# A change to a kernel

A Trainium2 kernel in raw Bass. Each change is traced through the code before it is run; then its result is given, and at the end why.

## The inputs

The reference program's inputs, by name, type and shape:

~~~text
x: float32 [3125, 128]
src: int32 [103125]
dst: int32 [103125]
edge_attr_64: float32 [103125, 64]
L0_gnn_W1: float32 [128, 128]
L0_gnn_b1: float32 [128]
L0_gnn_W2: float32 [128, 128]
L0_gnn_b2: float32 [128]
L1_gnn_W: float32 [128, 128]
L1_gnn_att: float32 [4, 32]
L2_gnn_gamma: float32 [128]
L2_gnn_beta: float32 [128]
L2_gnn_Wl: float32 [128, 256]
L2_gnn_bl: float32 [256]
L2_gnn_Wr: float32 [128, 256]
L2_gnn_br: float32 [256]
L2_gnn_att: float32 [2, 128]
L2_gnn_res_W: float32 [128, 128]
L2_gnn_bias: float32 [128]
L3_gnn_k2f_W: float32 [64, 128]
L3_gnn_Wi: float32 [128, 128]
L3_gnn_bi: float32 [128]
L3_gnn_Wj: float32 [128, 128]
L3_gnn_bj: float32 [128]
L3_gnn_res_int_W1: float32 [3, 128, 128]
L3_gnn_res_int_b1: float32 [3, 128]
L3_gnn_res_int_W2: float32 [3, 128, 128]
L3_gnn_res_int_b2: float32 [3, 128]
L3_gnn_dense_W: float32 [128, 128]
L3_gnn_dense_b: float32 [128]
L3_gnn_u: float32 [128]
L3_gnn_res_at_W1: float32 [2, 128, 128]
L3_gnn_res_at_b1: float32 [2, 128]
L3_gnn_res_at_W2: float32 [2, 128, 128]
L3_gnn_res_at_b2: float32 [2, 128]
~~~

## The kernel

This version passes the check below. Parts that the changes do not touch are left out, as marked.

~~~python
import math
from contextlib import ExitStack
import numpy as np
import concourse.bass as bass
from concourse import mybir
ALU = mybir.AluOpType
ACT = mybir.ActivationFunctionType
AX = mybir.AxisListType
F32 = mybir.dt.float32
I32 = mybir.dt.int32
BF16 = mybir.dt.bfloat16
FP16 = mybir.dt.float16
P = 128
F = 128
WIN = 20
PARTS = 3
# ... lines 17 to 30 left out
CHUNK = 512
BANKS = 8
GROUP = 24
BATCH = 4
MERGED = 8
# ... lines 36 to 46 left out
def over_tiles(eng, tiles, stages, head=1, ring=RING):
# ... lines 48 to 62 left out
def wait_count(eng, sem, count):
    if not isinstance(count, int) or count > 0:
        eng.wait_ge(sem, count)
# ... lines 66 to 70 left out
        self.tiles = ins["src_flat"].shape[0]
# ... lines 72 to 76 left out
        self.heads, self.stride, self.cells = heads, stride, heads * stride
# ... lines 78 to 88 left out
    def sem(self, name):
        s = self.ctx.enter_context(self.nc.semaphore(f"{self.name}_{name}"))
        self.sems.append(s)
        return s
# ... lines 93 to 125 left out
    k.fab = k.sb("fm_ab", [P, 2, N])
    k.fa, k.fb = k.fab[:, 0, :], k.fab[:, 1, :]
    k.acc = k.sb("acc", [P, 2, N])
# ... lines 129 to 134 left out
    k.cells = B * WIN
# ... lines 136 to 141 left out
    k.first = k.sb("first", [P, T])
# ... lines 143 to 150 left out
    k.small = k.sb("small", [P, 16])
# ... lines 152 to 163 left out
    k.weight_sum = k.sb("weight_sum", [P, T])
# ... lines 165 to 175 left out
    k.half = k.sb("half", [P, 1])
# ... lines 177 to 208 left out
    k.factor = k.edge_rows[0][0:k.soft1.cells, 0:T]
# ... lines 210 to 271 left out
            def _(sp):
                with nc.allow_non_contiguous_dma(reason="first destinations"):
                    for dst, src in edges:
                        sp.dma_start(dst[:, :], src).then_inc(loaded, 16)
                sp.wait_ge(loaded, 16 * len(edges))
# ... lines 277 to 369 left out
def place_windows(k):
    nc, T = k.nc, k.tiles
    with Stage(k, "windows") as st:
        placed, local = st.sem("placed"), st.sem("local")
        with st.block() as block:
            @block.vector
            def _(dve):
                dve.tensor_scalar(k.base[:, :], k.first[:, :], k.win_off[:, 0:1], None, ALU.add).then_inc(placed, 1)
# ... lines 378 to 398 left out
def place(k, dve, lo):
    dve.tensor_scalar(k.base[:, :], k.first[:, :], k.win_off[:, 0:1], None, ALU.add).then_inc(lo.placed, 1)
# ... lines 401 to 407 left out
def turn_locals(k, pe, lo):
    pe.wait_ge(lo.local, 1)
    for b, at, n in local_blocks(k):
        pe.transpose(k.bank[b][0:n, 0:P], k.local[:, at:at + n], k.ident[:, :]).then_inc(lo.turned, 1)
def copy_locals(k, act, lo):
    for b, at, n in local_blocks(k):
        act.wait_ge(lo.turned, b + 1)
        act.copy(local_copies(k)[0:n, at:at + P], k.bank[b][0:n, 0:P]).then_inc(lo.copied, 1)
def store_locals(k, sp, lo):
    flat = k.local_rows.rearrange("t (j e) -> (t j) e", e=P)
    for b, at, n in local_blocks(k):
        sp.wait_ge(lo.copied, b + 1)
        sp.dma_start(flat[at:at + n, :], local_copies(k)[0:n, at:at + P]).then_inc(lo.stored, 16)
    sp.wait_ge(lo.stored, 16 * len(local_blocks(k)))
def choose_passes(k, n_edges):
# ... lines 423 to 425 left out
    with Stage(k, "choice") as st:
        counted, summed, step = st.sem("counted"), st.sem("summed"), st.sem("step")
        with st.block() as block:
            @block.vector
            def _(dve):
                dve.tensor_reduce(k.small[:, 0:1], k.member[:, :], AX.X, ALU.add).then_inc(counted, 1)
# ... lines 432 to 442 left out
            def _(pe):
                pe.wait_ge(counted, 1)
                pe.matmul(k.bank[0][:, 0:1], k.ones[:, :], k.small[:, 0:1], start=True,
                          stop=True).then_inc(summed, 1)
# ... lines 447 to 454 left out
            def _(dve):
                dve.memset(k.win_off[:, :], 0.0)
def chunks(n):
    return [(c, min(c + CHUNK, n)) for c in range(0, n, CHUNK)]
def product_stage(k, name, count, product, engine, take):
    with Stage(k, name) as st:
        ready, taken = st.sem("product_ready"), st.sem("product_taken")
        with st.block() as block:
            @block.tensor
            def _(pe):
                for c in range(count):
                    wait_count(pe, taken, c + 1 - BANKS)
                    product(pe, c, k.bank[c % BANKS]).then_inc(ready, 1)
            def taker(eng):
                for c in range(count):
                    eng.wait_ge(ready, c + 1)
                    take(eng, c, k.bank[c % BANKS]).then_inc(taken, 1)
            if engine == "scalar":
                @block.scalar
                def _(act):
                    taker(act)
            else:
                @block.vector
                def _(dve):
                    taker(dve)
def add_to_nodes(k, name, src, dst):
    def product(pe, c, bank):
        lo, hi = chunks(k.n_nodes)[c]
# ... lines 483 to 486 left out
        lo, hi = chunks(k.n_nodes)[c]
# ... lines 488 to 494 left out
def project(k, name, src, jobs, clears=(), residual=None, late=(), fetch=()):
# ... lines 496 to 499 left out
    U, S = len(units), RING
# ... lines 501 to 513 left out
    def piece(u):
        size = PARTS * CHUNK
# ... lines 516 to 631 left out
            def _(act):
                for g in range(G):
                    act.copy(cut(parts[0], g), cut(rows, g)).then_inc(rounded[0], 1)
                for c in range(1, PARTS):
                    for g in range(G):
                        act.wait_ge(left[c - 1], g + 1)
                        act.copy(cut(parts[c], g), cut(rest, g)).then_inc(rounded[c], 1)
            @block.vector
            def _(dve):
                for c in range(PARTS - 1):
                    for g in range(G):
                        dve.wait_ge(rounded[c], g + 1)
                        if c > 0:
                            dve.wait_ge(left[c - 1], g + 1)
                        dve.tensor_tensor(cut(rest, g), cut(rows if c == 0 else rest, g), cut(parts[c], g),
                                          ALU.subtract).then_inc(left[c], 1)
def normalise(k, name, src, dst, relu=False, weigh=None, turned=None, func=None, scale=1.0, bias=0.0, total=None):
# ... lines 649 to 659 left out
    with Stage(k, name) as st:
        counted, step, varied, rooted = st.sem("counted"), st.sem("step"), st.sem("varied"), st.sem("rooted")
# ... lines 662 to 665 left out
        with st.block() as block:
            @block.vector
            def _(dve):
                def cut_part(g):
                    at = span(g)
# ... lines 671 to 702 left out
                else:
                    for g in vector_parts:
                        at = span(g)
# ... lines 706 to 710 left out
            def _(act):
# ... lines 712 to 715 left out
                for g in by_scalar:
                    at = span(g)
# ... lines 718 to 730 left out
            def _(pool):
                if relu:
                    pool.wait_ge(inverted, 1 if weigh is None else 2)
                    for n, g in enumerate(pooled):
                        at = span(g)
                        pool.wait_ge(cut, n + 1)
                        pool.tensor_tensor(dst[:, at, :], dst[:, at, :], inverse[:, at].unsqueeze(2).to_broadcast(
                            [P, at.stop - at.start, F]), ALU.mult).then_inc(pool_normed, 1)
# ... lines 739 to 743 left out
            def _(pe):
                if turned is not None:
                    for g in range(G):
                        at = span(g)
# ... lines 748 to 765 left out
def gather_sems(st, ring=RING):
# ... lines 767 to 777 left out
def count_degrees(k):
# ... lines 779 to 795 left out
    with Stage(k, "deg") as st:
        step, digits, high_ready, low_ready, counted = (st.sem("step"), st.sem("digits"), st.sem("high_ready"),
                                                        st.sem("low_ready"), st.sem("counted"))
# ... lines 799 to 802 left out
        with st.block() as block:
            @block.gpsimd
            def _(pool):
                pool.memset(k.fa[:, :], 0.0).then_inc(cleared, 1)
# ... lines 807 to 839 left out
            def _(pe):
                def counts(t):
                    pe.wait_ge(high_ready, t.t + 1)
                    pe.wait_ge(low_ready, t.t + 1)
                    for c in range(COUNT):
                        first = isinstance(t.t, int) and t.t == 0 and c == 0
# ... lines 846 to 853 left out
            def _(act):
                act.wait_ge(counted, steps)
                act.activation(found, k.bank[0][0:highs, 0:DIGIT], ACT.Sqrt, bias=k.ones[0:highs, 0:1],
                               scale=1.0).then_inc(rooted, 1)
            @block.sync
            def _(sp):
# ... lines 860 to 864 left out
                for table in k.sums:
                    sp.dma_start(table[0:k.n_nodes, :].rearrange("(b p) f -> p b f", p=P),
                                 k.fa[:, :].rearrange("p (b f) -> p b f", f=F)).then_inc(zeroed, 16)
                    sp.dma_start(table[k.n_nodes:k.n_nodes + P, :], k.fa[:, 0:F]).then_inc(zeroed, 16)
# ... lines 869 to 878 left out
        self.g, self.pair, self.par, self.size = g, pair, par, size
        self.t = g * GROUP
def over_groups(eng, tiles, lags, body):
# ... lines 882 to 898 left out
        step = st.sem("step")
        with st.block() as block:
            @block.vector
            def _(dve):
                dve.scalar_tensor_tensor(out=k.cell, in0=k.local[:, :], scalar=1.0, in1=k.src_high,
                                         op0=ALU.add, op1=ALU.add).then_inc(step, 1)
                dve.wait_ge(step, 1)
                dve.tensor_tensor(k.cell, k.cell, k.member[:, :], ALU.mult).then_inc(step, 1)
                dve.wait_ge(step, 2)
                dve.tensor_scalar(k.cell, k.cell, -1.0, None, ALU.add)
def split_sources(k):
    with Stage(k, "digits") as st:
        step = st.sem("step")
# ... lines 912 to 940 left out
def window_bases(k, eng, t, n):
    return k.nc.values_load_multi_w_load_instructions(
        k.base_i[0:1, bass.ds(t, n)], engines=[eng.engine], min_val=0, max_val=k.n_nodes - WIN,
        skip_runtime_bounds_check_because="the bases are limited to the nodes")[1]
# ... lines 945 to 953 left out
def keep_block_sums(k, act, summed, added, kept, g):
    act.wait_ge(summed, g.g + 1)
    wait_count(act, added, g.t - GROUP)
    act.copy(kept_sums(k, g), k.bank[4 + g.par][:, 0:g.size * WIN]).then_inc(kept, 1)
def add_windows(k, pool, kept, adds_begun, added, g):
    pool.wait_ge(kept, g.g + 1)
    pool.sem_inc(adds_begun, 1)
    for lo in range(0, g.size, BATCH):
        n = min(BATCH, g.size - lo)
        for i, at in enumerate(window_bases(k, pool, g.t + lo, n)):
            wait_count(pool, added, g.t + lo + i)
            a = k.acc[:, 0, bass.ds(at, WIN)]
            pool.tensor_tensor(a, a, kept_sums(k, g)[:, (lo + i) * WIN:(lo + i + 1) * WIN],
                               ALU.add).then_inc(added, 1)
def build_counts(k, parts):
    def one_pass():
        count_cells(k)
        with Stage(k, "build") as st:
            hot_ready, counted, evicted = st.sem("hot_ready"), st.sem("counted"), st.sem("evicted")
            summed, kept, adds_begun, added = st.sem("summed"), st.sem("kept"), st.sem("adds_begun"), st.sem("added")
# ... lines 974 to 976 left out
            with st.block() as block:
                @block.vector
                def _(dve):
                    def hots(now):
                        if now is None:
                            return
                        for i in range(now.size):
                            wait_count(dve, counted, now.t + i + 1 - RING)
                            cell_one_hots(k, dve, i % RING, now.t + i, 1).then_inc(hot_ready, 1)
                    over_groups(dve, k.tiles, (0,), hots)
                @block.gpsimd
                def _(pool):
                    def adds(now):
                        if now is not None:
                            add_windows(k, pool, kept, adds_begun, added, now)
                    over_groups(pool, k.tiles, (0,), adds)
                    pool.wait_ge(added, k.tiles)
                @block.tensor
                def _(pe):
                    def counts_and_sums(now, past):
                        if past is not None:
                            wait_count(pe, kept, past.g - 1)
                        for i in range(GROUP):
# ... lines 1000 to 1004 left out
                            if past is not None:
                                if i == 0:
                                    pe.wait_ge(evicted, past.t + past.size)
# ... lines 1008 to 1047 left out
                def _(sp):
                    def store(now):
                        if now is None:
                            return
                        sp.wait_ge(evicted, now.t + now.size)
                        sp.dma_start(k.all_counts[bass.ds(now.t, now.size), :, :].rearrange("t p c -> p t c"),
                                     k.counts[now.par][:, 0:now.size, :]).then_inc(stored[now.par], 16)
# ... lines 1055 to 1065 left out
            def _(dve):
                with dve.Fori(0, k.rebuild) as t:
                    dve.wait_ge(free, t + 1)
                    cell_one_hots(k, dve, 0, t).then_inc(hot_ready, 1)
            @block.tensor
            def _(pe):
                with pe.Fori(0, k.rebuild) as t:
                    pe.wait_ge(hot_ready, t + 1)
                    cell_counts(k, pe, 0, k.bank[0]).then_inc(counted, 1)
            @block.scalar
            def _(act):
                with act.Fori(0, k.rebuild) as t:
                    act.wait_ge(counted, t + 1)
                    act.copy(k.counts[0][:, 0, :], k.bank[0][:, 0:k.cells]).then_inc(evicted, 1)
            @block.sync
            def _(sp):
                sp.sem_inc(free, 1)
                with sp.Fori(0, k.rebuild) as t:
                    sp.wait_ge(evicted, t + 1)
                    sp.dma_start(k.all_counts[bass.ds(t, 1), :, :].rearrange("t p c -> (t p) c"),
                                 k.counts[0][:, 0, :]).then_inc(stored, 16)
                    sp.wait_ge(stored, t * 16 + 16)
                    sp.sem_inc(free, 1)
def sum_counted(k, parts):
    def one_pass():
        count_cells(k)
        rebuild_counts(k)
        with Stage(k, "counted") as st:
            loaded = [st.sem(f"loaded{i}") for i in range(2)]
            summed, kept, adds_begun, added = st.sem("summed"), st.sem("kept"), st.sem("adds_begun"), st.sem("added")
            with st.block() as block:
                @block.sync
                def _(sp):
                    def load(now):
                        if now is None:
                            return
                        wait_count(sp, summed, now.g - 1)
                        sp.dma_start(k.counts[now.par][:, 0:now.size, :],
                                     k.all_counts[bass.ds(now.t, now.size), :, :].rearrange("t p c -> p t c")
                                     ).then_inc(loaded[now.par], 16)
                    over_groups(sp, k.tiles, (0,), load)
                @block.tensor
                def _(pe):
                    def sums(now):
                        if now is None:
                            return
                        pe.wait_ge(loaded[now.par], (now.pair + 1) * 16)
                        wait_count(pe, kept, now.g - 1)
                        for b in range(k.blocks):
                            mm = block_sums(k, pe, parts, now, b)
                        mm.then_inc(summed, 1)
                    over_groups(pe, k.tiles, (0,), sums)
                @block.scalar
                def _(act):
                    def keep(now):
                        if now is not None:
                            keep_block_sums(k, act, summed, added, kept, now)
                    over_groups(act, k.tiles, (0,), keep)
                @block.gpsimd
                def _(pool):
                    def adds(now):
                        if now is not None:
                            add_windows(k, pool, kept, adds_begun, added, now)
                    over_groups(pool, k.tiles, (0,), adds)
                    pool.wait_ge(added, k.tiles)
# ... lines 1131 to 1133 left out
def load_pair(k, sp, table, ends, pairs, windows, dst_loaded, win_loaded, pair):
# ... lines 1135 to 1138 left out
    for i, at in enumerate(ends):
        slot = 2 * pair.slot + i
        sp.dma_start(windows[slot][0:WROWS, 0:width],
                     table[bass.ds(at, WIN), :, :].rearrange("n c f -> (n c) f")).then_inc(win_loaded[slot], 16)
def load_window(k, sp, table, at, dst_loaded, win_loaded, t):
    width = table.shape[2]
    sp.dma_start(k.dst_row[t.slot][0:HROWS, :],
                 k.local_rows[bass.ds(t.t, 1), :].to_broadcast([HROWS, TILE])).then_inc(dst_loaded[t.slot], 16)
    sp.dma_start(k.window[t.slot][0:WROWS, 0:width],
                 table[bass.ds(at, WIN), :, :].rearrange("n c f -> (n c) f")).then_inc(win_loaded[t.slot], 16)
# ... lines 1149 to 1151 left out
def scatter_filtered(k, table):
# ... lines 1153 to 1158 left out
    def one_pass():
        load_sources(k)
        with Stage(k, "filt") as st:
# ... lines 1162 to 1183 left out
            with st.block() as block:
                @block.sync
                def _(sp):
                    def loads(t):
                        at = window_base(k, sp, t)
# ... lines 1189 to 1192 left out
                        sp.dma_start(k.attr[t.two][:, :],
                                     attr[bass.ds(t.t, 1), :, :].rearrange("o c e -> (o c) e")).then_inc(
# ... lines 1195 to 1202 left out
                def _(pe):
# ... lines 1204 to 1221 left out
                    def dense(t, c):
                        first = isinstance(t.t, int) and t.t == 0 and c == 0
# ... lines 1224 to 1272 left out
                def _(dve):
# ... lines 1274 to 1296 left out
                    def places(t):
# ... lines 1298 to 1309 left out
                        dve.tensor_reduce(found, k.earlier[:, :, :], AX.X, ALU.add).then_inc(before_ready, 1)
# ... lines 1311 to 1328 left out
                    for b in range(full):
                        at = m[:, b * CHUNK:(b + 1) * CHUNK]
                        dve.tensor_tensor(at, at, k.bank[b][:, :], ALU.add).then_inc(bank_added, 1)
                    at = m[:, full * CHUNK:full * CHUNK + tail]
                    dve.wait_ge(tail_added, k.tiles + 1)
                    dve.tensor_tensor(at, at, k.tail_sum[:, 0:tail], ALU.add).then_inc(bank_added, 1)
# ... lines 1335 to 1352 left out
def attend(k, name, a, table, table_dst):
    gat = a.zs > 1
    width = F * a.zs
    cells, heads, stride = a.cells, a.heads, a.stride
# ... lines 1357 to 1374 left out
    def lanes(t):
        first = t.two * cells if gat else 0
# ... lines 1377 to 1395 left out
    with Stage(k, name) as st:
# ... lines 1397 to 1408 left out
        lo = Locals(st)
        with st.block() as block:
            @block.sync
            def _(sp):
                store_locals(k, sp, lo)
                sp.wait_ge(lo.limited, 1)
                def loads(pair):
                    ends = window_bases(k, sp, pair.t * 2, 2)
                    wait_count(sp, z_ready, pair.t * 2 + 2 - held)
                    sp.sem_inc(loads_begun, 1)
                    load_pair(k, sp, table_dst, ends, pairs, windows, dst_loaded, win_loaded, pair)
                over_tiles(sp, k.tiles // 2, [(0, loads)], head=2, ring=held // 2)
            @block.gpsimd
            def _(pool):
                for n in range(k.tiles):
                    t = Tile(n, n % ring, n // ring)
                    wait_count(pool, sums_ready, n + 1 - ring)
                    gather(k, pool, table, rows(t), gathers_begun, rows_loaded, t)
# ... lines 1427 to 1499 left out
            def _(act):
# ... lines 1501 to 1509 left out
                def raise_scores(t):
                    act.wait_ge(top_ready, t.t + 1)
                    wait_count(act, turned, t.t - 1)
                    act.activation(raised(t), score_bank(t), ACT.Exp, bias=k.neg_top[lanes(t), bass.ds(t.t, 1)],
                                   accum_out=k.weight_sum[lanes(t), bass.ds(t.t, 1)]).then_inc(raised_ready, 1)
# ... lines 1515 to 1518 left out
                def keep_sums(t):
                    act.wait_ge(sums_ready, t.t + 1)
                    c = F // heads
                    for h in range(heads):
                        m = act.copy(a.partial[h * c:(h + 1) * c, 0, bass.ds(t.t, 1), :].rearrange(
# ... lines 1524 to 1531 left out
            def _(dve):
# ... lines 1533 to 1544 left out
                def tops(t):
# ... lines 1546 to 1549 left out
                    dve.tensor_scalar(k.neg_top[lanes(t), bass.ds(t.t, 1)], raw, NEAR, None,
                                      ALU.min).then_inc(top_ready, 1)
                    if gat:
                        wait_count(dve, top_turned, t.t - 1)
                        dve.wait_ge(top_ready, t.t + 1)
                        dve.tensor_scalar(k.top_cells[lanes(t), :], a.place[lanes(t), :],
                                          k.neg_top[lanes(t), bass.ds(t.t, 1)], -1.0, ALU.mult,
# ... lines 1557 to 1561 left out
                def best_of_nodes(t):
                    at = window_base(k, dve, t)
                    dve.wait_ge(top_turned, t.t + 1)
                    dve.tensor_copy(k.rows[0:heads, bass.ds(t.t * WIN, WIN)], top_bank(t)).then_inc(top_kept, 1)
                    wait_count(dve, best, t.t)
                    m = k.node_top[:, bass.ds(at, WIN)]
                    dve.tensor_tensor(m, m, top_bank(t), ALU.max).then_inc(best, 1)
                def keep_sums(t):
                    dve.wait_ge(sums_turned, t.t + 1)
                    dve.tensor_copy(a.partial[:, :, bass.ds(t.t, 1), :].rearrange("p z t n -> p z (t n)"),
# ... lines 1572 to 1578 left out
def scale_columns(k, dve, a, out, columns, g):
    n = g.size
    return dve.tensor_tensor(out[0:a.lanes, 0:n * WIN].rearrange("p (t n) -> p t n", n=WIN),
                             columns[0:a.lanes, bass.ds(g.t, n)].unsqueeze(2).to_broadcast([a.lanes, n, WIN]),
                             a.place[:, :].unsqueeze(1).to_broadcast([a.lanes, n, WIN]), ALU.mult)
def tiles_of(flat, g):
    return flat[:, bass.ds(g.t * WIN, g.size * WIN)]
def merge_additive(k):
    a, heads, cells = k.soft1, HEADS1, k.soft1.cells
    planes = k.partial[:, :].rearrange("p (z t n) -> p z t n", z=2, n=WIN)
    flat, flat_sums = (k.partial[:, z * k.tiles * WIN:(z + 1) * k.tiles * WIN] for z in range(2))
    with Stage(k, "addm") as st:
        step, turned, spread, raised = st.sem("step"), st.sem("turned"), st.sem("spread"), st.sem("raised")
# ... lines 1592 to 1603 stand in the diff
                dve.tensor_reduce(k.small[0:cells, 0:1], k.neg_top[0:cells, :], AX.X, ALU.min).then_inc(step, 1)
                dve.wait_ge(turned, 1)
                dve.tensor_reduce(new, k.bank[0][0:1, 0:cells].rearrange("p (h n) -> p h n", h=heads), AX.X,
                                  ALU.min).then_inc(step, 1)
                dve.wait_ge(step, 2)
                dve.tensor_tensor(new, new, k.running[:, :], ALU.min).then_inc(step, 1)
                dve.wait_ge(step, 3)
                dve.tensor_tensor(change, new, k.running[:, :], ALU.subtract).then_inc(step, 1)
                dve.wait_ge(step, 4)
                dve.tensor_copy(k.running[:, :], new)
                dve.wait_ge(spread, 1)
                dve.tensor_tensor(k.small[0:cells, 4:4 + heads], k.bank[1][0:cells, 0:heads],
                                  a.own[:, :].rearrange("p (h c) -> p h c", h=heads)[:, :, 0], ALU.mult)
                dve.tensor_tensor(k.small[:, 8:8 + heads], k.bank[1][:, heads:2 * heads], k.head_mask[:, :],
                                  ALU.mult).then_inc(step, 1)
                dve.wait_ge(step, 5)
                dve.tensor_reduce(k.small[0:cells, 0:1], k.small[0:cells, 4:4 + heads], AX.X, ALU.add)
# ... lines 1621 to 1630 stand in the diff
                        scale_columns(k, dve, a, row_sums(now), k.weight_sum, now).then_inc(sums_ready, 1)
                    if past is not None:
                        dve.wait_ge(spread_ready, past.g + 1)
                        p = tiles_of(flat, past)
# ... lines 1635 to 1649 stand in the diff
                pe.wait_ge(step, 1)
                pe.transpose(k.bank[0][0:1, 0:cells], k.small[0:cells, 0:1], k.ident[0:cells, 0:cells]).then_inc(turned, 1)
                pe.wait_ge(step, 4)
                pe.matmul(k.bank[1][:, 0:2 * heads], k.ones[0:1, :], k.best[0:1, :], start=True,
                          stop=True).then_inc(spread, 1)
                def spreads(now):
                    if now is None:
                        return
                    n = now.size * WIN
                    pe.wait_ge(factors_ready, now.g + 1)
                    pe.wait_ge(sums_ready, now.g + 1)
                    wait_count(pe, scaled, now.g - 1)
                    wait_count(pe, rows_kept, now.g - 1)
                    pe.matmul(k.bank[2 + now.par][:, 0:n], a.own[:, :], factors(now)[0:cells, 0:n], start=True,
                              stop=True)
                    pe.matmul(k.bank[4 + now.par][:, 0:n], a.own[:, :], row_sums(now)[0:cells, 0:n], start=True,
                              stop=True).then_inc(spread_ready, 1)
                over_groups(pe, k.tiles, (0,), spreads)
            @block.scalar
            def _(act):
                act.wait_ge(step, 6)
                act.activation(k.factor[0:cells, :], k.neg_top[0:cells, :], ACT.Exp, bias=k.small[0:cells, 0:1],
                               scale=-1.0)
                act.activation(k.small[:, 1:2], k.small[:, 1:2], ACT.Exp).then_inc(raised, 1)
                act.wait_ge(raised, 1)
                act.mul(k.fb, k.fb, k.small[:, 1:2]).then_inc(second_rescaled, 1)
                def keep(now):
                    if now is None:
                        return
# ... lines 1679 to 1684 stand in the diff
    half = GROUP // 2
    with Stage(k, "gatm") as st:
        lowered, raised, sums_ready = [st.sem(f"lowered{i}") for i in range(2)], st.sem("raised"), st.sem("sums_ready")
        spread_ready, scaled, rows_ready = st.sem("spread_ready"), st.sem("scaled"), st.sem("rows_ready")
        added, rows_added, adds_begun = st.sem("added"), st.sem("rows_added"), st.sem("adds_begun")
        def row_sums(g):
            return k.raised[g.par]
        def kept_rows(g):
            return k.zact[g.par][k.sum_lanes, 1, :]
        def lower(eng, g, i, at):
            m = flat[:, bass.ds((g.t + i) * WIN, WIN)]
            return eng.tensor_tensor(m, m, k.node_top[:, bass.ds(at, WIN)], ALU.subtract)
        def own_tiles(g, lo, hi):
            return (0, 0) if g is None else (min(lo, g.size), min(hi, g.size))
        def lower_and_add(eng, now, past, first, last, lowered, add):
            lo, hi = own_tiles(now, first, last)
            size = 0 if past is None else past.size
            share = MERGED // 2
            for b in range(0, GROUP // MERGED):
                adds = range(b * MERGED, min((b + 1) * MERGED, size))
                lowers = range(min(lo + b * share, hi), min(lo + (b + 1) * share, hi))
                ends = window_bases(k, eng, past.t + b * MERGED, len(adds)) if adds else []
                tops = window_bases(k, eng, now.t + lowers.start, len(lowers)) if lowers else []
                for i in range(MERGED):
                    if i < len(adds):
                        add(adds[i], ends[i])
                    if i % 2 == 0 and i // 2 < len(lowers):
                        m = lower(eng, now, lowers[i // 2], tops[i // 2])
                        if lowers[i // 2] == hi - 1:
                            m.then_inc(lowered, 1)
            if now is not None and lo == hi:
                eng.sem_inc(lowered, 1)
        with st.block() as block:
            @block.vector
            def _(dve):
                def spread_and_add(now, past):
                    if past is not None:
                        n = past.size * WIN
                        dve.wait_ge(spread_ready, past.g + 1)
                        wait_count(dve, rows_added, past.t - GROUP)
                        dve.tensor_tensor(kept_rows(past)[:, 0:n], tiles_of(flat, past),
                                          k.bank[4 + past.par][0:heads, 0:n], ALU.mult).then_inc(rows_ready, 1)
                        for h in range(heads):
                            p = a.partial[:, h, bass.ds(past.t, past.size), :].rearrange("p t n -> p (t n)")
                            m = dve.tensor_tensor(p, p, k.bank[h * 2 + past.par][:, 0:n], ALU.mult)
                        m.then_inc(scaled, 1)
                    if now is not None:
                        wait_count(dve, spread_ready, now.g - 1)
                        scale_columns(k, dve, a, row_sums(now), k.weight_sum, now).then_inc(sums_ready, 1)
                    if past is not None:
                        dve.wait_ge(scaled, past.g + 1)
                        dve.sem_inc(adds_begun, 1)
                    def add(i, at):
                        wait_count(dve, added, past.t + i)
                        w = k.acc[:, :, bass.ds(at, WIN)]
                        dve.tensor_tensor(w, w, a.partial[:, :, bass.ds(past.t + i, 1), :].rearrange(
                            "p z t n -> p z (t n)"), ALU.add).then_inc(added, 1)
                    lower_and_add(dve, now, past, 0, half, lowered[0], add)
                over_groups(dve, k.tiles, (0, 2), spread_and_add)
            @block.scalar
            def _(act):
                def raise_tops(now):
                    if now is None:
                        return
                    act.wait_ge(lowered[0], now.g + 1)
                    act.wait_ge(lowered[1], now.g + 1)
                    m = tiles_of(flat, now)
                    act.activation(m, m, ACT.Exp).then_inc(raised, 1)
                over_groups(act, k.tiles, (0,), raise_tops)
            @block.tensor
            def _(pe):
                def spreads(now):
                    if now is None:
                        return
                    n = now.size * WIN
                    pe.wait_ge(raised, now.g + 1)
                    pe.wait_ge(sums_ready, now.g + 1)
                    wait_count(pe, scaled, now.g - 1)
# ... lines 1763 to 1767 left out
                over_groups(pe, k.tiles, (0,), spreads)
            @block.gpsimd
            def _(pool):
                def rows(now, past):
                    if past is not None:
                        pool.wait_ge(rows_ready, past.g + 1)
                    def add(i, at):
                        wait_count(pool, rows_added, past.t + i)
                        z = k.node_sum[:, bass.ds(at, WIN)]
                        pool.tensor_tensor(z, z, kept_rows(past)[:, i * WIN:(i + 1) * WIN],
                                           ALU.add).then_inc(rows_added, 1)
                    lower_and_add(pool, now, past, half, GROUP, lowered[1], add)
                over_groups(pool, k.tiles, (0, 2), rows)
                pool.wait_ge(rows_added, k.tiles)
def divide_additive(k):
    B, heads, c = k.blocks, HEADS1, F // HEADS1
    cs = chunks(k.n_nodes)
    with Stage(k, "div1") as st:
        sums_turned, step, ready, taken = st.sem("sums_turned"), st.sem("step"), st.sem("ready"), st.sem("taken")
        joined, sums_joined = st.sem("joined"), st.sem("sums_joined")
        with st.block() as block:
            @block.gpsimd
            def _(pool):
                for lo, hi in cs:
                    even = k.acc[:, 0, lo:hi]
                    pool.tensor_tensor(even, even, k.fa[:, lo:hi], ALU.add).then_inc(joined, 1)
            @block.tensor
            def _(pe):
                pe.wait_ge(sums_joined, 1)
                for b in range(B):
                    mm = pe.matmul(k.bank[7][:, b * heads:(b + 1) * heads], k.acc[:, 1, b * P:(b + 1) * P],
                                   k.ident[:, 0:F:c], start=True, stop=True)
                mm.then_inc(sums_turned, 1)
                for i, (lo, hi) in enumerate(cs):
                    pe.wait_ge(joined, i + 1)
                    for b in range(lo // P, hi // P):
                        mm = pe.transpose(k.bank[i][:, b * P - lo:(b + 1) * P - lo], k.acc[:, 0, b * P:(b + 1) * P],
# ... lines 1805 to 1807 left out
            def _(dve):
                dve.tensor_tensor(k.acc[:, 1, :], k.acc[:, 1, :], k.fb, ALU.add).then_inc(sums_joined, 1)
# ... lines 1810 to 1814 left out
                for i, (lo, hi) in enumerate(cs):
# ... lines 1816 to 1822 left out
                for i, (lo, hi) in enumerate(cs):
# ... lines 1824 to 1826 left out
def divide_gat(k):
    B, heads = k.blocks, HEADS2
    cs = chunks(k.n_nodes)
    srcs = [k.acc[:, 0, :], k.acc[:, 1, :], k.fb]
    with Stage(k, "div2") as st:
        sums_turned, step, ready = st.sem("sums_turned"), st.sem("step"), st.sem("ready")
        taken, summed = st.sem("taken"), st.sem("summed")
        with st.block() as block:
            @block.tensor
            def _(pe):
# ... lines 1837 to 1840 left out
                for i, (lo, hi) in enumerate(cs):
# ... lines 1842 to 1885 left out
def first_convolution(k, parts):
# ... lines 1887 to 1895 left out
    with Stage(k, "conv1") as st:
        product_ready, shifted, scaled, turned = (st.sem("product_ready"), st.sem("shifted"), st.sem("scaled"),
# ... lines 1898 to 1900 left out
        with st.block() as block:
            @block.tensor
            def _(pe):
# ... lines 1904 to 1909 left out
                def turns(u):
                    pe.wait_ge(scaled, u + 1)
# ... lines 1912 to 1922 left out
            def _(dve):
# ... lines 1924 to 1931 left out
                def scale(u):
# ... lines 1933 to 1936 left out
                    m.then_inc(scaled, 1)
# ... lines 1938 to 1941 left out
            def _(act):
# ... lines 1943 to 1945 left out
                for n in range(U + 3):
                    if n < U:
                        act.wait_ge(scaled, n + 1)
# ... lines 1949 to 1957 left out
            def _(pool):
                for n in range(U + 1):
                    if n < U:
                        pool.wait_ge(rounded[0], n + 1)
                        pool.tensor_tensor(columns(room, n), columns(rows, n), columns(parts[0], n),
                                           ALU.subtract).then_inc(left[0], 1)
                    if n > 0:
                        pool.wait_ge(rounded[1], n)
                        pool.tensor_tensor(columns(room, n - 1), columns(room, n - 1), columns(parts[1], n - 1),
                                           ALU.subtract).then_inc(left[1], 1)
                pool.wait_ge(left[1], U)
def second_convolution(k):
# ... lines 1970 to 1975 left out
    with Stage(k, "conv2") as st:
        product_ready, shifted, topped, raised = (st.sem("product_ready"), st.sem("shifted"), st.sem("topped"),
                                                  st.sem("raised"))
        inverted, scaled, added, pool_added = st.sem("inverted"), st.sem("scaled"), st.sem("added"), st.sem("pool_added")
        with st.block() as block:
            @block.tensor
            def _(pe):
                for u, (lo, hi) in enumerate(units):
                    for b in range(lo, hi):
                        mm = pe.matmul(k.bank[u][:, (b - lo) * P:(b - lo + 1) * P], sums[:, b * P:(b + 1) * P],
                                       k.w["L0_gnn_W2"][:, :], start=True, stop=True)
                    mm.then_inc(product_ready, 1)
            @block.vector
            def _(dve):
# ... lines 1990 to 1999 left out
                def finish(u):
# ... lines 2001 to 2003 left out
                    if u in direct:
# ... lines 2005 to 2009 left out
                        m.then_inc(added, 1)
# ... lines 2011 to 2016 left out
            def _(act):
                for u, (lo, hi) in enumerate(units):
                    act.wait_ge(topped, u + 1)
                    for b in range(lo, hi):
                        m = act.activation(logits[:, b, :], logits[:, b, :], ACT.Exp, bias=top[:, b:b + 1],
                                           accum_out=total[:, b:b + 1])
                    m.then_inc(raised, 1)
            @block.gpsimd
            def _(pool):
                for n, u in enumerate(pooled):
                    lo, hi = units[u]
                    pool.wait_ge(inverted, u + 1)
                    pool.tensor_tensor(logits[:, lo:hi, :], logits[:, lo:hi, :],
                                       inverse[:, lo:hi].unsqueeze(2).to_broadcast([P, hi - lo, F]),
                                       ALU.mult).then_inc(scaled, 1)
                    pool.wait_ge(scaled, n + 1)
                    pool.tensor_tensor(k.x[:, lo:hi, :], k.x[:, lo:hi, :], logits[:, lo:hi, :],
                                       ALU.add).then_inc(pool_added, 1)
                pool.wait_ge(pool_added, len(pooled))
# ... lines 2036 to 2072 left out
            def _(act):
                act.preload_act_table_set("natural_log_exp_and_others")
                for c, (lo, hi) in enumerate(cs):
                    act.wait_ge(folded, c + 1)
                    act.activation(low[:, lo:hi], low[:, lo:hi], ACT.Exp).then_inc(raised, 1)
                    act.wait_ge(raised, c + 1)
                    act.activation(low[:, lo:hi], low[:, lo:hi], ACT.Ln, bias=k.half[:, 0:1],
                                   scale=0.5).then_inc(logged, 1)
            @block.tensor
            def _(pe):
                for c, (lo, hi) in enumerate(cs):
                    pe.wait_ge(soft_ready, c + 1)
                    pe.matmul(k.bank[c][:, 0:hi - lo], weight, soft[:, lo:hi], start=True,
                              stop=True).then_inc(ready, 1)
# ... lines 2087 to 2111 left out
def ssp_chain(k, name, layers, soft, shifted):
# ... lines 2113 to 2127 left out
    with Stage(k, name) as st:
        pool_capped, capped, raised, logged = (st.sem("pool_capped"), st.sem("capped"), st.sem("raised"),
                                               st.sem("logged"))
        joined, ready, rows_ready, scaled = st.sem("joined"), st.sem("ready"), st.sem("rows_ready"), st.sem("scaled")
        with st.block() as block:
            @block.scalar
            def _(act):
                act.preload_act_table_set("natural_log_exp_and_others")
                for n in range(len(steps) + 1):
# ... lines 2137 to 2143 left out
                    if n > 0:
                        _, layer, lo, hi = steps[n - 1]
                        act.wait_ge(raised, n)
                        act.activation(soft[:, lo:hi], soft[:, lo:hi], ACT.Ln,
                                       bias=k.half[:, 0:1]).then_inc(logged, 1)
            @block.tensor
            def _(pe):
                for n, layer, lo, hi in steps:
                    pe.wait_ge(joined, n + 1)
                    pe.matmul(k.bank[n % BANKS][:, 0:hi - lo], layer.weight, soft[:, lo:hi], start=True,
                              stop=True).then_inc(ready, 1)
            @block.gpsimd
            def _(pool):
                for n, layer, lo, hi in steps:
                    if by_pool[n]:
                        wait_count(pool, rows_ready, rows_so_far(n) - C)
                        wait_count(pool, ready, n + 1 - C)
                        pool.tensor_scalar(soft[:, lo:hi], layer.src[:, lo:hi], CAP, None,
                                           ALU.min).then_inc(pool_capped, 1)
                pool.wait_ge(pool_capped, sum(by_pool))
            @block.vector
            def _(dve):
# ... lines 2166 to 2188 left out
                dve.tensor_scalar(shifted[:, 0:1], layers[-1].bias, LN2, None, ALU.add).then_inc(scaled, 1)
                for i, last in enumerate(lasts):
                    if not kept[i]:
                        dve.tensor_scalar(shifted[:, i:i + 1], last.bias, -LN2, None, ALU.add).then_inc(scaled, 1)
                dve.tensor_scalar(k.fa[:, :], k.fa[:, :], k.w["L3_gnn_u"][:, 0:1], -LN2, ALU.mult,
                                  ALU.add).then_inc(scaled, 1)
                dve.wait_ge(scaled, 2 + len(layers) - sum(kept))
# ... lines 2196 to 2206 left out
    k.earlier = k.fb[:, 0:SENT * P].rearrange("p (j e) -> p j e", e=P)
# ... lines 2208 to 2219 left out
            def _(pe):
                turn_locals(k, pe, places)
            @block.scalar
            def _(act):
                copy_locals(k, act, places)
            @block.vector
            def _(dve):
                place(k, dve, places)
                dve.tensor_scalar(k.spare[:, :], k.iota_p[:, :], float(k.n_nodes), None, ALU.add)
                for lo in range(0, N, k.cells):
                    hi = min(lo + k.cells, N)
                    dve.tensor_scalar(k.iota_n[:, lo:hi], k.iota_c[:, 0:hi - lo], float(lo - N // 2), None, ALU.add)
                dve.tensor_copy(k.src_f, k.sources[:, :])
                dve.tensor_scalar(k.src_c, k.sources[:, :], float(-(N // 2)), None, ALU.add)
            @block.sync
            def _(sp):
                store_locals(k, sp, places)
def collect_sums(k):
    tables = k.sums
    total = k.h
    with Stage(k, "coll") as st:
        loaded = [st.sem(f"loaded{i}") for i in range(3)]
        added = st.sem("added")
        bufs = [k.wide[:, 0, :], k.wide[:, 1, :], k.acc[:, 1, :]]
        with st.block() as block:
            @block.sync
            def _(sp):
                for n, table in enumerate(tables):
                    wait_count(sp, added, n - 2)
                    sp.dma_start(bufs[n % 3].rearrange("p (b f) -> p b f", f=F),
                                 table[0:k.n_nodes, :].rearrange("(b p) f -> p b f", p=P)).then_inc(loaded[n % 3], 16)
            @block.vector
            def _(dve):
                for n in range(len(tables)):
                    dve.wait_ge(loaded[n % 3], 16 * (n // 3 + 1))
                    wait_count(dve, added, n)
                    buf = bufs[n % 3].rearrange("p (b f) -> p b f", f=F)
                    if n == 0:
                        dve.tensor_copy(total[:, :, :], buf).then_inc(added, 1)
                    else:
                        dve.tensor_tensor(total[:, :, :], total[:, :, :], buf, ALU.add).then_inc(added, 1)
    def product(pe, c, bank):
        lo, hi = chunks(k.n_nodes)[c]
# ... lines 2263 to 2266 left out
        lo, hi = chunks(k.n_nodes)[c]
# ... lines 2268 to 2297 left out
            def _(sp):
                sp.dma_start(k.out[0:full * P, :].rearrange("(b p) f -> p b f", p=P),
                             k.x[:, 0:full, :]).then_inc(stored, 16)
                sp.dma_start(k.out[full * P:n, :], k.x[0:n - full * P, full, :]).then_inc(stored, 16)
                sp.wait_ge(stored, 32)
# ... lines 2303 to 2322 left out
    blocks, tiles = ceil_div(n, P), ceil_div(n_edges, 2 * TILE) * 2
# ... lines 2324 to 2345 left out
~~~

## The check

Each version is built for the chip and then run in the instruction-level simulator with its race detector on. The run must end, and the outputs must be finite and agree with the reference within bounds. A version can fail by a data race, a semaphore race, a deadlock, NaN or inf, wrong values, a read of memory that it has not written, or a refusal by the build. The simulator fills memory that was never written with NaN and refuses most reads of bytes that still belong to an earlier tile.

## Change 1, to the kernel above

~~~diff
--- before.py
+++ after.py
@@ -1592,12 +1592,20 @@
         factors_ready, sums_ready, rows_ready = st.sem("factors_ready"), st.sem("sums_ready"), st.sem("rows_ready")
         spread_ready, scaled, rows_kept = st.sem("spread_ready"), st.sem("scaled"), st.sem("rows_kept")
         adds_begun = st.sem("adds_begun")
-        added, rescaled, second_rescaled = st.sem("added"), st.sem("rescaled"), st.sem("second_rescaled")
+        added, pool_added = st.sem("added"), st.sem("pool_added")
+        rescaled, second_rescaled = st.sem("rescaled"), st.sem("second_rescaled")
         new, change = k.best[0:1, 0:heads], k.best[0:1, heads:2 * heads]
+        added_by_vector = k.tiles // GROUP * (GROUP // 2) + k.tiles % GROUP // 2
         def factors(g):
             return k.raised[g.par]
         def row_sums(g):
             return k.zact[g.par][:, 0, :]
+        def add_tiles(eng, into, past, first, n, done, earlier):
+            for i, at in enumerate(window_bases(k, eng, past.t + first, n)):
+                wait_count(eng, done, earlier + i)
+                w = into[:, :, bass.ds(at, WIN)]
+                eng.tensor_tensor(w, w, planes[:, :, bass.ds(past.t + first + i, 1), :].rearrange(
+                    "p z t n -> p z (t n)"), ALU.add).then_inc(done, 1)
         with st.block() as block:
             @block.vector
             def _(dve):
@@ -1621,10 +1629,11 @@
                 dve.tensor_reduce(k.small[:, 1:2], k.small[:, 8:8 + heads], AX.X, ALU.add).then_inc(step, 1)
                 dve.wait_ge(raised, 1)
                 dve.tensor_tensor(k.weight_sum[0:cells, :], k.weight_sum[0:cells, :], k.factor[0:cells, :], ALU.mult)
-                dve.tensor_scalar(k.acc[:, :, :], k.acc[:, :, :], k.small[:, 1:2], None, ALU.mult).then_inc(rescaled, 1)
-                dve.tensor_scalar(k.fa, k.fa, k.small[:, 1:2], None, ALU.mult).then_inc(rescaled, 1)
-                dve.wait_ge(rescaled, 2)
                 def spread_and_add(now, past):
+                    if now is not None and isinstance(now.g, int) and now.g == 1:
+                        for half in (k.fa, k.acc[:, 0, :], k.acc[:, 1, :]):
+                            dve.tensor_scalar(half, half, k.small[:, 1:2], None, ALU.mult).then_inc(rescaled, 1)
+                        dve.wait_ge(rescaled, 3)
                     if now is not None:
                         wait_count(dve, spread_ready, now.g - 1)
                         scale_columns(k, dve, a, factors(now), k.factor, now).then_inc(factors_ready, 1)
@@ -1635,15 +1644,8 @@
                         dve.tensor_tensor(p, p, k.bank[2 + past.par][:, 0:past.size * WIN], ALU.mult).then_inc(scaled, 1)
                         dve.wait_ge(scaled, past.g + 1)
                         dve.wait_ge(rows_kept, past.g + 1)
-                        dve.wait_ge(second_rescaled, 1)
                         dve.sem_inc(adds_begun, 1)
-                        for lo in range(0, past.size, MERGED):
-                            n = min(MERGED, past.size - lo)
-                            for i, at in enumerate(window_bases(k, dve, past.t + lo, n)):
-                                wait_count(dve, added, past.t + lo + i - 1)
-                                w = (k.acc if (lo + i) % 2 == 0 else k.fab)[:, :, bass.ds(at, WIN)]
-                                dve.tensor_tensor(w, w, planes[:, :, bass.ds(past.t + lo + i, 1), :].rearrange(
-                                    "p z t n -> p z (t n)"), ALU.add).then_inc(added, 1)
+                        add_tiles(dve, k.acc, past, 0, past.size // 2, added, past.g * (GROUP // 2))
                 over_groups(dve, k.tiles, (0, 1), spread_and_add)
             @block.tensor
             def _(pe):
@@ -1679,6 +1681,19 @@
                     act.wait_ge(spread_ready, now.g + 1)
                     act.copy(tiles_of(flat_sums, now), k.bank[4 + now.par][:, 0:now.size * WIN]).then_inc(rows_kept, 1)
                 over_groups(act, k.tiles, (0,), keep)
+            @block.gpsimd
+            def _(pool):
+                pool.wait_ge(rescaled, 1)
+                pool.wait_ge(second_rescaled, 1)
+                def add(past):
+                    if past is None:
+                        return
+                    pool.wait_ge(scaled, past.g + 1)
+                    pool.wait_ge(rows_kept, past.g + 1)
+                    first = past.size // 2
+                    add_tiles(pool, k.fab, past, first, past.size - first, pool_added, past.g * (GROUP // 2))
+                over_groups(pool, k.tiles, (0,), add)
+                pool.wait_ge(pool_added, k.tiles - added_by_vector)
 def merge_gat(k):
     a, heads, cells = k.soft2, HEADS2, k.soft2.cells
     flat = k.rows[0:heads, :]
~~~

### Trace

1. The diff, in order.
   - Hunk 1: adds semaphore `pool_added`, the constant `added_by_vector` and the helper `add_tiles`, which reads `planes` and `base_i` and updates a [P, 2, WIN] window of `into`.
   - Hunk 2: removes the two rescales (`k.acc`, `k.fa`) and `dve.wait_ge(rescaled, 2)` ahead of `spread_and_add`. It puts three rescales (`k.fa`, both halves of `k.acc`) and `dve.wait_ge(rescaled, 3)` inside the body for `now.g == 1`.
   - Hunk 3: removes `dve.wait_ge(second_rescaled, 1)` and the alternating adds into `k.acc`/`k.fab`. Vector now adds `size // 2` tiles into `k.acc` only.
   - Hunk 4: a new gpsimd program adds the other tiles into `k.fab`.

2. Counts of the split. `GROUP` is 24, so a full group gives 12 tiles to each engine.
   - Vector, g=0: waits on `added` run 0..11. For g=1 `earlier` is 12 and the waits are 12..23. A middle group g=5 starts at 60, after five groups of 12.
   - Pool has the same values on `pool_added`.
   - `tiles = ceil_div(...) * 2` is even and 24 is even, so a tail is even. A tail of 10 gives 5 and 5; the smallest tail, 2, gives 1 and 1. No zero-length base load arises.
   - Final pool wait: `k.tiles - added_by_vector`. With 58 tiles, `added_by_vector` is 24 + 5 = 29, and Pool makes 12 + 12 + 5 = 29 increments. The counts agree.

3. Can overlapping windows collide? Each add waits for all earlier adds of its own engine, and the engines write different buffers: `k.acc` for Vector, `k.fab` (`fa`, `fb`) for Pool. The Pool waits also cover the Trainium skill's GPSIMD engine reference, which says consecutive Pool instructions form no barrier between cores. This closes.

4. Are Pool's inputs ready? Plane 0 of tiles in `past` is written by Vector with `.then_inc(scaled, 1)`, plane 1 by Scalar with `.then_inc(rows_kept, 1)`. Pool waits for `past.g + 1` on both. At g=0 that is 1 and 1; at g=5 it is 6 and 6. Later groups write other tile columns. The operands are SBUF only, so the engine may read and write them. Twelve bases are held at once, as `lower_and_add` already holds 8 `ends` and 4 `tops`. This closes.

5. Is `k.fab` rescaled before Pool's first add? The loop order is `k.fa`, `k.acc[:, 0, :]`, `k.acc[:, 1, :]`, so `rescaled` at 1 denotes `k.fa`. `fb` comes from Scalar through `second_rescaled`. Pool waits for both. Vector no longer touches `fb` in this stage, so its removed `second_rescaled` wait leaves nothing open.

6. Is `k.acc` rescaled before Vector's first add? With lags (0, 1), the call with `now.g` 1 has `past.g` 0. The rescales and `wait_ge(rescaled, 3)` stand ahead of `add_tiles` in that call. This needs g=1 to be a Python integer in `over_groups`, whose body is left out; if it were a register, nothing would increment `rescaled` and Pool would stall. The printed lines do not decide this.

7. The removed block also took a wait, `dve.wait_ge(rescaled, 2)`. What else did it order? Just before it stood `dve.tensor_tensor(k.weight_sum[0:cells, :], k.weight_sum[0:cells, :], k.factor[0:cells, :], ALU.mult)`, which has no increment. Formerly the acc and fa multiplies followed on the same engine, and reaching 2 also meant that `weight_sum` was finished. Only then did group 0 begin.

8. The new order on Vector for group 0, line by line:
   - `dve.wait_ge(raised, 1)`: Scalar's factors.
   - multiply writing `k.weight_sum`, no increment.
   - the `now.g == 1` branch is skipped, since g is 0.
   - `wait_count(dve, spread_ready, now.g - 1)`: the count is -1, so no wait is emitted.
   - `scale_columns(k, dve, a, factors(now), k.factor, now)` reads `k.factor`, increments `factors_ready`.
   - `scale_columns(k, dve, a, row_sums(now), k.weight_sum, now)` reads `k.weight_sum` for tiles 0..23, increments `sums_ready`.
   
   No wait stands between the write and the read of `k.weight_sum`. The line numbers of the second hunk run up to the printed continuation, so no unseen line sits between them.

9. Does queue order suffice for that pair? The Trainium skill's page on VectorE says the DRAIN does not make a same-engine read-after-write safe and that a semaphore removes the hazard. It also reports that one intervening Vector instruction removed the stale read in measurements, and the `k.factor` scaling does intervene here. That concerns values on silicon; it establishes no semaphore order between the two accesses. The surrounding stage orders such pairs explicitly even across an intervening instruction: `k.small[0:cells, 4:...]` is written, another multiply with `.then_inc(step, 1)` follows, and `dve.wait_ge(step, 5)` precedes the reduction. The split into parts likewise waits on Vector's own `left[c - 1]` with other groups between.

10. Could a different wait close it indirectly? `raised` precedes the write. `factors_ready` is waited on only by Tensor. The first Vector wait that follows is `rescaled` at 3, in the g=1 call, or `spread_ready` at 1 for `past.g` 0; both come after group 0's read. The suspicion therefore stays open for the accesses [0:cells, 0:24] of `weight_sum`.

11. Are the later groups affected? From g=1 on, `wait_ge(rescaled, 3)` has passed, which again covers the `weight_sum` write. Only group 0 is exposed, and every run executes it.

12. Forecast. The counts, split windows and Pool inputs hold. The static g=1 question hangs on lines left out and remains a lesser risk. The unordered write and read of `k.weight_sum` on Vector is in the program text on every schedule and is met at the first group. The race detector is expected to report it before values matter.

Verdict before the run: it fails with a data race (chance of passing: 10 in 100).

### Result

The version failed with a data race.

~~~text
RaceCondition: Single-core race (core 0)
READ(weight_sum) without proper synchronization with prior op WRITE(weight_sum) which is DVE instruction #2744, but this READ is only synchronized with DVE instructions through #2743.
Prior Instruction I-16504 : DVE TensorTensor wait:S[addm_raised]>=1 out=[dt.float32@weight_sum_set:[[202, 80], [1, 202]]] in=[dt.float32@weight_sum_set:[[202, 80], [1, 202]], dt.float32@edge_rows0_set:[[512, 80], [1, 202]]] op=AluOpType.mult 
Current Instruction I-16506 : DVE TensorTensor out=[dt.float32@zact0_set:[[1024, 80], [1, 480]]] in=[dt.float32@weight_sum_set:[[202, 80], [1, 24], [0, 20]], dt.float32@place1_set:[[20, 80], [0, 24], [1, 20]]] op=AluOpType.mult  update:S[addm_sums_ready]++1
~~~

## Trying a fix

Steps 7, 8 and 10 found this. The prior write I-16504 is the `k.weight_sum` multiply, Vector #2744; the current read I-16506 is group 0's `row_sums` scaling, [1, 24] of 202 columns, synchronized only through #2743. Hunk 2 removed the covering wait; a seventh `step` replaces it.

~~~diff
--- before.py
+++ after.py
@@ -1629,5 +1629,7 @@
                 dve.tensor_reduce(k.small[:, 1:2], k.small[:, 8:8 + heads], AX.X, ALU.add).then_inc(step, 1)
                 dve.wait_ge(raised, 1)
-                dve.tensor_tensor(k.weight_sum[0:cells, :], k.weight_sum[0:cells, :], k.factor[0:cells, :], ALU.mult)
+                dve.tensor_tensor(k.weight_sum[0:cells, :], k.weight_sum[0:cells, :], k.factor[0:cells, :],
+                                  ALU.mult).then_inc(step, 1)
+                dve.wait_ge(step, 7)
                 def spread_and_add(now, past):
                     if now is not None and isinstance(now.g, int) and now.g == 1:
~~~

The printed increments bring `step` to 6 before Scalar raises `raised`; the multiply follows `raised`, so it makes 7 and races with no earlier `step` wait. Vector then starts group 0 with `weight_sum` finished. The deferred rescales and Pool's waits stay unchanged. The remaining risk is step 6's static g=1 in the left-out body of `over_groups`, or a fault in the new Pool program that the first race hid; both look small. Chance of passing: 87 in 100.

The patched version passed the check.

The run confirms that the seventh `step` closes the race and that no second fault stood behind it in this check; the patched version was not run on a chip. It cures the fault and keeps the split of the adds and the deferred rescales. It orders slightly more than the race needs: group 0's `k.factor` scaling, which does not read `k.weight_sum`, also waits for that multiply, as it did before the change.

## Why change 1 failed

The rule that decides the case comes from the message: a read on the same engine needs a wait or an explicit drain that covers the write. Before the change, `dve.wait_ge(rescaled, 2)` gave that cover ahead of group 0.

The Trainium skill's VectorE page says the DRAIN does not make such a read safe, but also that one intervening Vector op removed the stale value when measured. The `k.factor` scaling intervenes here, so a chip would probably read right values (not run).

The trace in hindsight. The forecast before the change was run was right. Steps 7, 8 and 10 decided it, and they hold.

The message's row length of 202 suggests 202 tiles: 8 full groups and a tail of 10. Then `added_by_vector` is 8 * 12 + 5 = 101, and Pool also makes 101, so step 2's balance holds there too.

Step 6 rested on the left-out body of `over_groups`. The patched version keeps the `now.g == 1` branch and Pool's waits on `rescaled`, and its run ended without a deadlock, so that doubt is settled: group 1 arrives as a Python integer. The run also bears out steps 3 to 5 as far as the check goes.

To carry over. When a change moves instructions together with their semaphore wait, list every earlier instruction that the wait covered and no remaining wait covers, with or without an increment of its own, and find the first access in the new order that conflicts with it (a read or write of its output, or a write of its input), starting with group 0 where computed wait counts are not positive.
